# A change to a kernel

A Trainium2 kernel in raw Bass. Each change is traced through the code before it is run; then its result is given, and at the end why.

## The inputs

From the reference program:

~~~python
kernel_name = 'mk_lm_tower_d2_tok_ids768_r4_55d991'
~~~

The reference program's inputs, by name, type and shape:

~~~text
x: int32 [32, 128]
mask_BS_i1_0: int32 [32, 128]
L0_tok_tok_w: float32 [30522, 192]
L0_tok_pos_w: float32 [128, 192]
L0_tok_type_w: float32 [2, 192]
L0_tok_gamma: float32 [192]
L0_tok_beta: float32 [192]
L0_attn_Wq: float32 [192, 192]
L0_attn_Wk: float32 [192, 192]
L0_attn_Wv: float32 [192, 192]
L0_ffn_phi: float32 [64, 16, 192]
L0_ffn_ln_g: float32 [64, 192]
L0_ffn_ln_b: float32 [64, 192]
L0_ffn_w1: float32 [64, 192, 384]
L0_ffn_b1: float32 [64, 384]
L0_ffn_w2: float32 [64, 384, 192]
L0_ffn_b2: float32 [64, 192]
L1_attn_w_qkv: float32 [576, 192]
L1_attn_w_proj: float32 [192, 192]
L1_attn_b_proj: float32 [192]
L1_ffn_router_w: float32 [192, 8]
L1_ffn_w1: float32 [8, 192, 768]
L1_ffn_b1: float32 [8, 768]
L1_ffn_w2: float32 [8, 768, 192]
L1_ffn_b2: float32 [8, 192]
~~~

## The kernel

This version passes the check below. Parts that the changes do not touch are left out, as marked.

~~~python
from contextlib import ExitStack
import concourse.bass as bass
from concourse import mybir
import numpy as np
F32 = mybir.dt.float32
F32R = mybir.dt.float32r
I32 = mybir.dt.int32
ALU = mybir.AluOpType
ACT = mybir.ActivationFunctionType
AX_X = mybir.AxisListType.X
ds = bass.ds
P = 128
NB = 32
D = 192
# ... lines 15 to 17 left out
NE0 = 64
SP_E = 16
NS = NE0 * SP_E
NC = NS // P
H0 = 384
NH = 12
HD = D // NH
NE1 = 8
H1 = 768
CAP = P * NB // NE1
# ... lines 28 to 37 left out
def keep_busy(pe, T, out, n):
    for _ in range(n):
        pe.matmul(out, T["spare"][:, 0:P], T["spare"][:], start=True, stop=True)
# ... lines 41 to 43 left out
class Steps:
    def __init__(self, eng, sem, turn=0, per_turn=0, start=0):
        self.eng, self.sem, self.base, self.n, self.per_turn = eng, sem, turn * per_turn + start, 0, per_turn
    def did(self, ins):
        ins.then_inc(self.sem, 1)
        self.n += 1
        return ins
    def wait(self):
        self.eng.wait_ge(self.sem, self.base + self.n)
    def wait_apart(self):
        wait_apart(self.eng, self.sem, self.base + self.n)
    def link(self, ins):
        self.did(ins)
        self.wait()
# ... lines 58 to 62 left out
class Alloc:
    def __init__(self, nc, ctx):
        self.nc, self.ctx, self.sems = nc, ctx, []
    def sb(self, name, shape, dt=F32):
        return self.ctx.enter_context(self.nc.sbuf_tensor(name, shape, dt))
    def sem(self, name):
        self.sems.append(self.nc.alloc_semaphore(name))
        return self.sems[-1]
# ... lines 71 to 73 left out
def tower_program(nc, ins, out):
    with ExitStack() as ctx:
        al = Alloc(nc, ctx)
        T = {}
# ... lines 78 to 82 left out
        T["bank"] = ctx.enter_context(nc.psum_tensor("bank", [P, 8, 512], F32))
# ... lines 84 to 87 left out
        T["ys"] = nc.dram_tensor("slot_outputs", [NS, NB, D], F32, kind="Internal").ap()
# ... lines 89 to 93 left out
        with ExitStack() as c1:
            small = ExpertLoads(Alloc(nc, c1), al, "e0", NE0, H0, T["xs"].rearrange("s b d -> (s b) d"),
                                ins["w1_0"], ins["b1_0"], ins["w2_0"], (ins["ln_g"], ins["ln_b"]))
            with ExitStack() as c2:
# ... lines 98 to 102 left out
                for n, shape in (("M", [P, 2, D]), ("Wv", [P, 2, D]),
                                 ("causal", [P, P]), ("pos0", [P, D]), ("dtype", [P, D]),
                                 ("maskf", [P, NB]), ("gamma", [P, D]), ("beta", [P, D]),
                                 ("phiT0", [P, NS]), ("phiT1", [P, NS])):
                    T[n] = a2.sb(n, shape)
                T["ids"] = a2.sb("ids", [P, NB], I32)
                T["phi_norm"] = a2.sb("phi_norm", [P, 2, SP_E])
                tower_sems = tower_phase(nc, ins, T, small)
            with ExitStack() as c3:
                early = CombineLoads(Alloc(nc, c3), al, T, ins)
                expert_phase(nc, T, "e0", small, T["ys"].rearrange("s b d -> (s b) d"), ins["b2_0"], ACT.Gelu, al,
                             then=early)
# ... lines 115 to 127 stand in the diff
        self.src, self.w1, self.b1T, self.w2, self.ln = rows, w1, b1T, w2, ln
        self.w1raw = [sb(f"w1raw{u}", [P, 2, hid]) for u in range(2)]
        self.w2s = [sb(f"w2_{u}", [P, self.MT, D]) for u in range(2)]
        self.b1s = sb("b1", [P, self.MT, n_exp])
        self.rows_in, self.w1_in = [sem(f"rows_in{u}") for u in range(2)], [sem(f"w1_in{u}") for u in range(2)]
        self.w2_in, self.small_in = [sem(f"w2_in{u}") for u in range(2)], sem("small_in")
        self.w1_hi_ready, self.w1_split = sem("w1_hi_ready"), sem("w1_split")
        if ln is not None:
            self.sums = [sb(f"slot_sums{u}", [P, 4, 1 + D]) for u in range(2)]
            self.lng, self.lnb = sb("ln_gain", [P, 2, n_exp]), sb("ln_shift", [P, 2, n_exp])
            self.rows = [sb(f"rows{u}", [P, 4, D + DR]) for u in range(2)]
            self.xf = sb("x_full", [P, 2, 512])
            self.xhi = [sb(f"x_hi{u}", [P, 2, 512], F32R) for u in range(2)]
            self.xlo = [sb(f"x_lo{u}", [P, 512], F32R) for u in range(2)]
            self.xst = [sb(f"x_hi_over_lo{u}", [P, 512], F32R) for u in range(2)]
            self.w1hi, self.w1lo = [[sb(f"w1{part}0", [P, 2, hid], F32R)] for part in ("hi", "lo")]
            self.st6, self.mv = sb("ln_stats", [P, 4, 6]), [sb(f"ln_mean_var{u}", [P, 4, 2]) for u in range(2)]
            self.eps_s2 = [sb(f"ln_eps_s2{u}", [P, 4]) for u in range(2)]
            self.ve, self.rs = [[sb(f"{k}{u}", [P, 4]) for u in range(2)] for k in ("ln_var_eps", "ln_rstd")]
            self.var_ready, self.rstd_ready, self.normed = sem("ln_var_ready"), sem("ln_rstd_ready"), sem("rows_normed")
            self.ln_steps, self.norm_steps = sem("ln_steps"), sem("norm_steps")
# ... lines 149 to 156 stand in the diff
    def load_sums(self, sp, n, u):
        sp.dma_start(self.sums[u][:], self.src[ds(n * 512, 512), :].rearrange("(p j) d -> p j d", j=4)
                     ).then_inc(self.rows_in[u], 16)
    def load_rows(self, sp, n, u):
        x = self.src[ds(n * 4 * P, 4 * P), :].rearrange("(p j) d -> p j d", j=4)
        sp.dma_start(self.rows[u][:, :, 0:D], x[:, :, TAG:]).then_inc(self.rows_in[u], 16)
        sp.dma_start(self.rows[u][:, :, D:], x[:, :, TAG + P:TAG + D]).then_inc(self.rows_in[u], 16)
    def load_w1(self, sp, n, u):
        w = self.w1[ds(n, 1), :, :].rearrange("a d h -> (a d) h")
# ... lines 166 to 171 left out
    def load_small(self, sp):
# ... lines 173 to 177 left out
        sp.dma_start(self.b1s[:], self.b1T).then_inc(self.small_in, 16)
    def first_stats(self, dve, u):
        wait_apart(dve, self.rows_in[u], 16)
        st = Steps(dve, self.ln_steps, u, 9)
# ... lines 182 to 188 left out
        st.wait()
# ... lines 190 to 193 left out
    def first_norm(self, dve, u):
# ... lines 195 to 199 left out
        dve.tensor_copy(self.rows[u][:, :, D:], self.rows[u][:, :, P:D]).then_inc(self.normed, 1)
# ... lines 201 to 220 left out
    def first_split(self, dve, minus_upper):
        dve.wait_ge(self.x_hi_ready, 1)
        dve.tensor_tensor(self.xlo[0][:], self.xf[:, 0, :], self.xhi[0][:, 0, :].bitcast(F32), ALU.subtract)
        dve.scalar_tensor_tensor(self.xst[0][:], self.xhi[0][:, 1, :].bitcast(F32), minus_upper[:, 0:1],
                                 self.xf[:, 1, :], ALU.mult, ALU.add).then_inc(self.x_split, 1)
# ... lines 226 to 233 left out
class CombineLoads:
    def __init__(self, sb_of, sem_of, T, ins):
        sb, sem = sb_of.sb, sem_of.sem
        self.T, self.ins = T, ins
        self.lg = [sb(f"slot_logits{u}", [P, NC, P]) for u in range(2)]
        self.nmb = [sb(f"token_neg_max_rows{u}", [P, P]) for u in range(2)]
        self.Wraw = sb("Wqkv", [P, 2, 3 * D])
        self.Whi, self.Wlo = sb("Wqkv_hi", [P, 2, 3 * D], F32R), sb("Wqkv_lo", [P, 2, 3 * D], F32R)
        self.cos, self.sin = sb("rope_cos", [P, 2 * D]), sb("rope_sin", [P, 2 * D])
        self.rank, self.numbers = sb("rank", [P, NE1]), sb("token_numbers", [P, NB])
        self.cT = sb("combineT", [P, NC, P])
        self.W_in, self.tables_in, self.router_in = sem("qkv_weights_in"), sem("attn1_tables_in"), sem("router_in")
        self.lg_in = [sem(f"slot_logits_in{u}") for u in range(2)]
# ... lines 247 to 257 stand in the diff
            sp.wait_ge(self.T["kept_stored"][u], 16 * ((NG * NC // 2 + 2 - u) // 3))
# ... lines 259 to 264 stand in the diff
        sp.dma_start(self.rank[:], ins["rank"].partition_broadcast(P)).then_inc(self.router_in, 16)
        sp.dma_start(self.numbers[:], ins["numbers"]).then_inc(self.router_in, 16)
    def scalar(self, act):
        act.wait_ge(self.W_in, 48)
# ... lines 269 to 274 stand in the diff
                          ).then_inc(self.C_ready, 1)
        dve.wait_ge(self.W_hi_ready, 1)
        dve.tensor_tensor(self.Wlo[:], self.Wraw[:], self.Whi[:].bitcast(F32), ALU.subtract).then_inc(self.W_split, 1)
def tower_phase(nc, ins, T, small):
    with ExitStack() as ctx:
        al = Alloc(nc, ctx)
        sb, sem = al.sb, lambda n: al.sem(f"tower_{n}")
        bank, ident, h, half = T["bank"], T["ident"], T["h"], T["half"]
        ids = T["ids"]
        maski, type0, type1 = sb("maski", [P, NB], I32), sb("type0", [P, D]), sb("type1", [P, D])
# ... lines 285 to 329 left out
        stored = T["sums_stored"]
# ... lines 331 to 359 left out
        with nc.Block() as block:
            @block.sync
            def _(sp):
# ... lines 363 to 380 left out
                def slot(t, s, e, a, x, n0, n1, n2, f):
# ... lines 382 to 386 left out
                    if n2 is not None:
                        g, c = divmod(n2, NC)
                        sp.wait_ge(stage_ready, n2 + 1)
                        sp.dma_start(T["xs"][c * P:(c + 1) * P, g * GB:(g + 1) * GB, :],
                                     stage[:, n2 % 3, :, :]).then_inc(stored[n2 % 3], 16)
                    if t == LAST and s == 2:
                        for g in range(NG - 3, NG):
                            sp.wait_ge(stored[g * NC % 3], 16 * (g * NC // 3 + 1))
# ... lines 395 to 400 left out
            def _(pool):
# ... lines 402 to 406 left out
                def rsqrt(ready, value, out, of, done):
                    pool.wait_ge(ready, value)
                    pool.tensor_tensor(out, of, half[:], ALU.pow).then_inc(done, 1)
# ... lines 410 to 445 left out
            def _(dve):
                st = Steps(dve, vector_steps)
                def norm_stats(g, st6, mv, ve, ready):
# ... lines 449 to 453 left out
                    st.wait()
                    dve.tensor_scalar(ve[:], mv[:, :, 1], EPS, None, ALU.add).then_inc(ready, 1)
                def add_types(e):
# ... lines 457 to 460 left out
                    st.wait()
# ... lines 462 to 464 left out
                def embed(e, s):
# ... lines 466 to 470 left out
                    if s == 1:
# ... lines 472 to 474 left out
                        if e == 0:
                            dve.wait_ge(M_hi_ready, 1)
                            dve.tensor_tensor(Mlo[:], T["M"][:, :, 0:P], Mhi[:].bitcast(F32), ALU.subtract)
                            dve.tensor_tensor(M_rest[:, :, DR:], T["M"][:, :, P:D], M_rest[:, :, 0:DR].bitcast(F32),
                                              ALU.subtract).then_inc(M_split, 1)
                    if s == 2:
                        dve.wait_ge(erstd, 2 * e + 1)
                        st.wait()
# ... lines 483 to 502 left out
                def attn(a, s):
                    if s == 0:
# ... lines 505 to 507 left out
                        dve.scalar_tensor_tensor(xTboth[:], xThi[:, 1, :].bitcast(F32), T["minus_upper"][:, 0:1],
                                                 xT[:, 1, :], ALU.mult, ALU.add).then_inc(xT_split, 1)
# ... lines 510 to 525 left out
                def slot_input(x, s):
# ... lines 527 to 538 left out
                    if s == 3:
                        dve.wait_ge(x_hi_took, 2 * x + 1)
                        dve.tensor_tensor(T["x_lo"][x % 2][:], b5, T["x_hi"][x % 2][:].bitcast(F32),
                                          ALU.subtract).then_inc(x_lo_ready, 1)
                    if s == 4:
                        dve.wait_ge(x_hi_took, 2 * x + 2)
                        dve.scalar_tensor_tensor(T["x_hi_over_lo"][x % 2][:], xhi1[:].bitcast(F32),
                                                 T["minus_upper"][:, 0:1], b5, ALU.mult, ALU.add).then_inc(x_split, 1)
                def running_max(n):
# ... lines 548 to 552 left out
                    if c == 1:
                        past(dve, mT_done, d - 1)
                        so_far = kept_columns(n - 1)
                    else:
                        dve.wait_ge(run_max_ready, run_maxes(n - 1))
                        so_far = group4(rm)
                    dve.tensor_tensor(group4(rm), so_far, kept_columns(n), ALU.max).then_inc(run_max_ready, 1)
# ... lines 560 to 564 left out
                def phi_normed(k):
                    dve.wait_ge(phi_powed, k + 1)
                    phi = T[f"phiT{k}"][:].rearrange("d (n p) -> d n p", p=SP_E)
                    dve.tensor_tensor(phi, phi, T["phi_norm"][:, k:k + 1, :].broadcast_to([P, NE0, SP_E]),
                                      ALU.mult).then_inc(phi_scaled, 1)
                def phi_lo(k):
                    dve.wait_ge(phi_hi_ready, k + 1)
                    dve.tensor_tensor(T[f"phi_lo{k}"][:], T[f"phiT{k}"][:], T[f"phi_hi{k}"][:].bitcast(F32),
                                      ALU.subtract).then_inc(phi_ready, 1)
# ... lines 574 to 627 left out
                dve.memset(zero[:, :, 1:2], float(NB * P)).then_inc(zeroed, 1)
# ... lines 629 to 635 left out
            def _(act):
# ... lines 637 to 690 left out
                def keep_logits(n):
                    if n == 2:
                        act.wait_ge(T["xm_filled"], 16 * NE1 * CAP // (4 * P))
# ... lines 694 to 732 left out
                act.activation(nm_rows[:], b5[0:NB, 0:P], ACT.Copy).then_inc(nm_rows_ready, 1)
            @block.tensor
            def _(pe):
# ... lines 736 to 809 left out
                def turn_max(f):
                    pe.wait_ge(run_max_ready, (f + 1) * (NC - 1))
# ... lines 812 to 879 left out
                pe.transpose(b5[0:NB, 0:P], T["nm"][:], ident[:]).then_inc(nm_turned, 1)
                keep_busy(pe, T, bank[:, 6, :], 4)
        return al
def past(eng, sem, value, wait=None):
    if not isinstance(value, int) or value > 0:
        if wait:
            wait(eng, sem, value)
        else:
            eng.wait_ge(sem, value)
def expert_phase(nc, T, name, L, dst, b2, act_fn, sem_of, routed_to=None, then=None):
    n_exp, hid, MT, src, ln = L.n_exp, L.hid, L.MT, L.src, L.ln
    turns = n_exp // 2
    routed = routed_to is not None
    halves = 2 if routed else 1
    with ExitStack() as ctx:
        sb = lambda n, *a: Alloc(nc, ctx).sb(f"{name}_{n}", *a)
        sem = lambda n: sem_of.sem(f"{name}_{n}")
        bank, ident = T["bank"], T["ident"]
        rows = L.rows
# ... lines 899 to 919 left out
        b2_in, stored = [sem(f"b2_in{u}") for u in range(2)], [sem(f"stored{u}") for u in range(2)]
# ... lines 921 to 931 left out
        def hbank(u, m):
            return bank[:, 2 + (u * MT + m) % 2, :]
# ... lines 934 to 941 left out
        with nc.Block() as block:
            @block.sync
            def _(sp):
# ... lines 945 to 957 left out
                def turn(i):
                    for u in range(2):
# ... lines 960 to 966 left out
                        if not isinstance(n, int) or n + 2 < n_exp:
# ... lines 968 to 971 left out
                if not routed:
                    for k in range(3):
                        sp.wait_ge(T["sums_stored"][k], 16 * ((NG * NC + 2 - k) // 3))
# ... lines 975 to 981 stand in the diff
                    def turn(i):
                        for u in range(2):
                            n = i * 2 + u
                            pool.wait_ge(var_ready, n + 1)
                            past(pool, normed, n - 1)
                            pool.tensor_tensor(rs[u][:], ve[u][:], half[:], ALU.pow).then_inc(rstd_ready, 1)
# ... lines 988 to 993 stand in the diff
                    def turn(i):
                        for u in range(2):
                            n = i * 2 + u
                            for j in range(4):
                                if j % 2 == 0:
                                    wait_apart(pool, gated, 2 * n + j // 2 + 1)
                                pool.indirect_dma_start(
# ... lines 1001 to 1003 left out
                                    oob_is_err=False, compute_op=ALU.add).then_inc(stored[u], 16)
                    each_pair(pool, turn)
                    for u in range(2):
                        pool.wait_ge(stored[u], 64 * turns)
            @block.tensor
            def _(pe):
                def turn_rows(n, u):
                    if ln is not None:
                        pe.wait_ge(normed, n + 1)
                    else:
                        pe.wait_ge(rows_in[u], 32 * (n // 2 + 1) if isinstance(n, int) else (n - u) * 16 + 32)
# ... lines 1015 to 1048 left out
                if routed:
                    idle_bank = bank[:, 7, :]
                    keep_busy(pe, T, idle_bank, 4)
                    turn_rows(0, 0)
                    keep_busy(pe, T, idle_bank, 4)
# ... lines 1054 to 1060 stand in the diff
                    act.dma_start(b2s[u][:], b2[ds(n, 1), :].rearrange("a d -> (a d)").partition_broadcast(P)
                                  ).then_inc(b2_in[u], 16)
                def load_tags(n, u):
# ... lines 1064 to 1083 left out
                def send(n, u):
                    if routed:
                        past(act, gated, 2 * (n - 1))
                        for k in range(2):
                            act.wait_ge(y_added, 2 * n + k + 1)
                            act.activation(stage[u][:, 2 * k:2 * k + 2, :], ysum[u][:, 2 * k:2 * k + 2, :], act_fn
                                           ).then_inc(act_steps, 1)
                    else:
                        act.wait_ge(y_added, n + 1)
                        act.dma_start(dst[ds(n * 512, 512), :].rearrange("(p j) d -> p j d", j=4),
                                      stage[u][:]).then_inc(stored[u], 16)
                def turn(i):
                    for u in range(2):
# ... lines 1097 to 1107 left out
                        if not isinstance(n, int) or n + 1 < n_exp:
                            load_b2(n + 1, 1 - u)
                        if not isinstance(n, int) or n + 2 < n_exp:
                            take_x(n + 2, u)
                load_b2(0, 0)
                act.activation(loaded[:], T["half"][:, 0:1], act_fn)
                if routed:
                    act.wait_ge(small_in, 16)
# ... lines 1116 to 1127 stand in the diff
                    dve.wait_ge(x_hi_ready, n + 1)
                    dve.tensor_tensor(xlo[u][:], xf[:, 0, :], f32(xhi[u][:, 0, :]), ALU.subtract)
                    dve.scalar_tensor_tensor(xst[u][:], f32(xhi[u][:, 1, :]), lo_sign[:, 0:1], xf[:, 1, :],
                                             ALU.mult, ALU.add).then_inc(x_split, 1)
                def w1_lo(n, u):
                    dve.wait_ge(w1_hi_ready, n + 1)
                    dve.tensor_tensor(w1lo[u][:], w1raw[u][:], f32(w1hi[u][:]), ALU.subtract).then_inc(w1_split, 1)
                def slot_stats(n, u):
                    wait_apart(dve, rows_in[u], 16 * (n // 2 + 1) if isinstance(n, int) else (n - u) * 8 + 16)
# ... lines 1137 to 1144 left out
                    st.wait()
                    dve.tensor_tensor(ve[u][:], mv[u][:, :, 1], eps_s2[u][:], ALU.add).then_inc(var_ready, 1)
                def slot_norm(n, u):
# ... lines 1148 to 1153 left out
                    dve.tensor_copy(rows[u][:, :, D:], rows[u][:, :, P:D]).then_inc(normed, 1)
                def turn(i):
                    for u in range(2):
                        n = i * 2 + u
                        if not isinstance(n, int) or n + 1 < n_exp:
                            split_x(n + 1, 1 - u)
                        if not isinstance(n, int) or (2 if routed else 1) <= n + 1 < n_exp:
                            w1_lo(n + 1, 1 - u)
                        if ln is not None and isinstance(n, int) and n == 0:
                            slot_stats(2, 0)
                            slot_norm(2, 0)
                        if ln is not None and (not isinstance(n, int) or n + 3 < n_exp):
                            slot_stats(n + 3, 1 - u)
# ... lines 1167 to 1172 stand in the diff
                        y_in = ybank(u).rearrange("p a (c d) -> p a c d", c=2)
                        for k in range(halves):
                            part = slice(k * (2 // halves), (k + 1) * (2 // halves))
# ... lines 1176 to 1178 left out
                def gate(n, u, i):
                    dve.wait_ge(tags_in[u], 16 * (i + 1))
                    dve.tensor_copy(numbers[u][:], tags[u][:, :, 1:2])
                    for k in range(2):
                        js = slice(2 * k, 2 * k + 2)
                        dve.wait_ge(act_steps, 2 * n + k + 1)
                        dve.tensor_tensor(ysum[u][:, js, :], stage[u][:, js, :],
                                          tags[u][:, js, 0:1].broadcast_to([P, 2, D]), ALU.mult).then_inc(gated, 1)
                if routed:
                    split_x(0, 0)
# ... lines 1189 to 1196 stand in the diff
        sb, sem = al.sb, sem_of.sem
# ... lines 1198 to 1204 stand in the diff
        x4 = sb("x4", [P, D + DR])
        x4hi, x4lo, x4both = sb("x4T_hi", [P, 2 * P], F32R), sb("x4T_lo", [P, P], F32R), sb("x4T_hi_over_lo", [P, P], F32R)
        Wp = early.Wp
        straight, crossed = sb("rope_straight", [P, 2 * D]), sb("rope_crossed", [P, 2 * D])
        qk = sb("qk_padded", [P, 2 * NH, 2 * HD])
        vs = [sb(f"v_by_head{u}", [P, NH, 2 * HD]) for u in range(2)]
# ... lines 1211 to 1221 left out
        limit, so_far_wide = sb("expert_limit", [P, NE1]), sb("counted_so_far", [P, P])
        nlm, lx = sb("router_neg_max", [P, 2]), sb("router_less_max", [P, 2, NE1])
        lex, lsum = sb("router_exp", [P, 2, NE1]), sb("router_sum", [P, 2])
        ranked, first = sb("ranked", [P, 2, NE1]), sb("first", [P, 2])
        onehot_wide, over = sb("onehot", [P, P]), sb("over_limit", [P, 2, NE1])
        onehot, so_far = [w[:, 0:2 * NE1].rearrange("p (j e) -> p j e", e=NE1) for w in (onehot_wide, so_far_wide)]
# ... lines 1228 to 1244 stand in the diff
        router_out = bank[:, 7, 0:2 * P].rearrange("p (j e) -> p j e", e=P)[:, :, 0:NE1]
        counts_out = bank[:, 7, 0:2 * NE1].rearrange("p (j e) -> p j e", e=NE1)
        NPAIR = NB // 2
        def each_turn(turn):
            def batch(b):
                return b if 0 <= b < NB else None
# ... lines 1251 to 1256 left out
        def bank7_free(eng, a, r, z):
            eng.wait_ge(S["S_exp"], 4 * (NB if a is None else a + 1))
            past(eng, S["counts_read"], r if r is not None else z)
            past(eng, S["logits_read"], r if r is not None else z + 1)
        with nc.Block() as block:
            @block.sync
            def _(sp):
                def load_logits(b):
                    past(sp, S["C_exp"], b - 1)
# ... lines 1266 to 1276 stand in the diff
                    if t == NB - 4:
                        large.load_first_weights(sp)
                    if 0 <= t - 4 < NB:
# ... lines 1280 to 1282 left out
                for k in range(3):
                    sp.wait_ge(scattered[k], 32 * ((NPAIR + 2 - k) // 3))
                large.load_rows(sp, 0, 0)
# ... lines 1286 to 1296 stand in the diff
                                       ).then_inc(S[f"ln{k + 4}_rstd"], 1)
                def turn(t, u, n, y, q, a, p, r, z, w):
                    if w is not None:
                        pool.wait_ge(S["placed"], w + 1)
                        pool.wait_ge(S["numbered"], w + 1)
                        for j in range(2):
                            pool.indirect_dma_start(
                                out=T["xm"], out_offset=bass.IndirectOffsetOnAxis(ap=to_i[w % 3][:, j:j + 1], axis=0),
                                in_=x5[w % 3][:, j, :], in_offset=None, bounds_check=NE1 * CAP - 1,
# ... lines 1306 to 1310 left out
                    if t == 1:
                        pool.memset(upto[:], 1.0).then_inc(S["pool_tables"], 1)
                        pool.memset(ones[:], 1.0).then_inc(S["pool_tables"], 1)
                        pool.wait_ge(S["pool_tables"], 2)
                        pool.affine_select(out=upto[:], in_=upto[:], compare_op=ALU.is_ge, fill=0.0, base=0,
                                           pattern=[[1, P]], channel_multiplier=-1).then_inc(S["pool_tables"], 1)
                    if z is not None:
                        if z == 0:
                            pool.wait_ge(router_in, 64)
# ... lines 1320 to 1326 left out
            def _(pe):
                def heads_of(o, c, done):
                    matmuls(pe, o, [
                        (x4hi[:, 0:P], Whi[:, 0, c]), (x4hi[:, 0:P], Wlo[:, 0, c]), (x4lo[:], Whi[:, 0, c]),
                        (x4both[:], Whi[:, 1, c]), (x4both[:], Wlo[:, 1, c])]).then_inc(S[done], 1)
                def turn(t, u, n, y, q, a, p, r, z, w):
                    if t >= NB + 2:
# ... lines 1334 to 1346 stand in the diff
                    if q is not None:
                        if q == 0:
                            pe.wait_ge(S["W_split"], 1)
# ... lines 1350 to 1352 left out
                        heads_of(bank[:, 2, 0:2 * D], slice(0, 2 * D), "qk_done")
# ... lines 1354 to 1367 left out
                    if z is not None:
                        bank7_free(pe, a, r, z)
                        if z == 0:
                            pe.wait_ge(S["pool_tables"], 3)
# ... lines 1372 to 1391 left out
                    if r is not None:
                        if r == 0:
                            pe.wait_ge(router_in, 64)
# ... lines 1395 to 1406 left out
                    if q is not None:
# ... lines 1408 to 1416 left out
                        for g in range(3):
                            gs = slice(g * P, (g + 1) * P)
                            for s in range(4):
                                rows = slice(32 * s, 32 * s + HD)
# ... lines 1421 to 1445 left out
            def _(act):
                def exp_combine(b):
                    act.wait_ge(S["C_ready"], b + 1)
                    past(act, S["Y_done"], b)
                    act.activation(cT[:], lg[b % 2][:], ACT.Exp).then_inc(S["C_exp"], 1)
                def turn(t, u, n, y, q, a, p, r, z, w):
# ... lines 1452 to 1483 left out
                    if a is not None:
                        act.wait_ge(S["einvT_done"], a + 1)
                        past(act, S["o_ready"], a)
# ... lines 1487 to 1493 stand in the diff
                        act.activation(by_halves[:, :, 0:4:3, :],
                                       bank[:, 3, 0:D].rearrange("p (i b d) -> p i b d", b=2, d=HD), ACT.Copy).then_inc(S["v_took"], 1)
                    if t in (NB + 2, NB + 3):
                        k = t - NB - 2
                        act.wait_ge(large.w1_in[k], 48)
                        act.activation(large.w1hi[k][:], large.w1raw[k][:], ACT.Copy).then_inc(large.w1_hi_ready, 1)
                act.wait_ge(S["router_cleared"], 1)
                act.dma_start(rw0[:, 0:NE1], ins["router"][0:P]).then_inc(router_in, 16)
                act.dma_start(rw1[DR:P, 0:NE1], ins["router"][P:D]).then_inc(router_in, 16)
# ... lines 1503 to 1507 left out
            def _(dve):
                st = Steps(dve, steps)
                def less_max(b):
                    dve.wait_ge(lg_in[b % 2], 32 * (b // 2 + 1))
                    dve.tensor_tensor(lg[b % 2][:], lg[b % 2][:], nmb[b % 2][:].unsqueeze(1)
                                      .broadcast_to([P, NC, P]), ALU.add).then_inc(S["C_ready"], 1)
# ... lines 1514 to 1519 left out
                def read_counts(z):
                    dve.wait_ge(S["counted"], z + 1)
                    st.did(dve.tensor_tensor(so_far[:, 0, :], so_far[:, 1, :], onehot[:, 1, :], ALU.add))
                    st.link(dve.tensor_tensor(over[:], counts_out, limit[:].unsqueeze(1).broadcast_to([P, 2, NE1]),
                                              ALU.is_ge))
                    dve.scalar_tensor_tensor(rows8[:], over[:], float(NE1 * CAP), counts_out, ALU.mult, ALU.add
                                             ).then_inc(S["counts_read"], 1)
                def widen():
                    dve.tensor_copy(einv_wide[:, 0, :].rearrange("p (g s d) -> p g s d", g=2, s=4),
                                    einv[:, :, 0:2].rearrange("p s g -> p g s").unsqueeze(3)
                                    .broadcast_to([P, 2, 4, HD]))
# ... lines 1531 to 1536 stand in the diff
                            dve.wait_ge(S["S_done"], 4 * a + 2 * k + 2)
                            dve.tensor_reduce(nmx[:, 2 * k:2 * k + 2, :], bank[:, 4 + 2 * k:6 + 2 * k, 0:3 * P]
                                              .rearrange("p s (g n) -> p s g n", g=3), AX_X, ALU.max,
                                              negate=True).then_inc(S["head_max"], 1)
                    if w is not None:
                        past(dve, scattered[w % 3], 32 * (w // 3))
                        dve.wait_ge(S["counts_read"], w + 1)
                        st.did(dve.tensor_tensor(rows8[:], rows8[:], onehot, ALU.mult))
# ... lines 1545 to 1550 left out
                    if p is not None:
# ... lines 1552 to 1554 left out
                        dve.tensor_tensor(oT[:], head_out, einvT[:], ALU.mult).then_inc(S["o_ready"], 1)
# ... lines 1556 to 1564 left out
                    if w is not None:
                        st.wait()
# ... lines 1567 to 1571 left out
                    if y is not None:
                        dve.wait_ge(S["Y_done"], y + 1)
# ... lines 1574 to 1578 left out
                    if y is not None:
                        dve.wait_ge(steps, inverse)
                        dve.scalar_tensor_tensor(h[:, y, :], bank[:, 0, 0:D], cinv[:, 0:1], h[:, y, :],
                                                 ALU.mult, ALU.add).then_inc(S["h2_ready"], 1)
                    if q is not None:
# ... lines 1584 to 1587 left out
                        if q == 0:
                            dve.wait_ge(tables_in, 48)
                            dve.wait_ge(S["padded"], 1)
# ... lines 1591 to 1640 left out
                    if y is not None:
# ... lines 1642 to 1644 left out
                        dve.scalar_tensor_tensor(x4both[:], x4hi[:, P:2 * P].bitcast(F32), T["minus_upper"][:, 0:1],
                                                 x4T[:, P:2 * P], ALU.mult, ALU.add).then_inc(S["x4_split"], 1)
                    if p is not None:
                        dve.wait_ge(S["ln5_rstd"], p + 1)
                        past(dve, scattered[p // 2 % 3], 32 * (p // 6))
                        dve.tensor_scalar(x5[p // 2 % 3][:, p % 2, TAG:], h[:, p, :], mv[:, 1, 0:1], rs[:, 1:2],
                                          ALU.subtract, ALU.mult).then_inc(S["x5_ready"], 1)
                    if t in (NB + 3, NB + 4):
                        k = t - NB - 3
                        dve.wait_ge(large.w1_hi_ready, k + 1)
                        dve.tensor_tensor(large.w1lo[k][:], large.w1raw[k][:], large.w1hi[k][:].bitcast(F32),
                                          ALU.subtract).then_inc(large.w1_split, 1)
# ... lines 1657 to 1672 stand in the diff
def host_layout(inputs):
    a = {k: np.asarray(v) for k, v in inputs.items()}
    return {
# ... lines 1676 to 1706 left out
def kernel(**inputs):
# ... lines 1708 to 1711 left out
    ins = {n: nc.dram_tensor(f"in_{n}", v.shape, mybir.dt.from_np(v.dtype), kind="ExternalInput").ap()
# ... lines 1713 to 1717 left out
~~~

## The check

Each version is built for the chip and then run in the instruction-level simulator with its race detector on. The run must end, and the outputs must be finite and agree with the reference within bounds. A version can fail by a data race, a semaphore race, a deadlock, NaN or inf, wrong values, a read of memory that it has not written, or a refusal by the build. The simulator fills memory that was never written with NaN and refuses most reads of bytes that still belong to an earlier tile.

## Change 1, to the kernel above

~~~diff
--- before.py
+++ after.py
@@ -115,13 +115,13 @@
                 tower_sems.free_sems()
                 with ExitStack() as c4:
                     large = ExpertLoads(Alloc(nc, c4), al, "e1", NE1, H1, T["xm"], ins["w1_1"], ins["b1_1"],
-                                        ins["w2_1"])
+                                        ins["w2_1"], slots=early.slots)
                     large.xf, large.xhi, large.xlo, large.xst = small.xf, small.xhi, small.xlo, small.xst
                     combine_phase(nc, ins, T, out_rows, early, large, al)
                     expert_phase(nc, T, "e1", large, None, ins["b2_1"], ACT.Gelu_apprx_tanh, al, routed_to=out_rows)
         al.free_sems()
 class ExpertLoads:
-    def __init__(self, sb_of, sem_of, name, n_exp, hid, rows, w1, b1T, w2, ln=None):
+    def __init__(self, sb_of, sem_of, name, n_exp, hid, rows, w1, b1T, w2, ln=None, slots=None):
         sb = lambda n, *a: sb_of.sb(f"{name}_{n}", *a)
         sem = lambda n: sem_of.sem(f"{name}_{n}")
         self.n_exp, self.hid, self.MT = n_exp, hid, hid // P
@@ -149,8 +149,7 @@
             self.turned, self.x_taken = sem("turned"), sem("x_taken")
             self.x_hi_ready, self.x_split = sem("x_hi_ready"), sem("x_split")
         else:
-            self.slots = [sb(f"slot_outputs_then_w1_part{k}", [P, NC * (D + 1)]) for k in range(2)]
-            parts = [w[:, 0:2 * hid].bitcast(F32R).rearrange("p (k h) -> p k h", k=2) for w in self.slots]
+            parts = [w[:, 0:2 * hid].bitcast(F32R).rearrange("p (k h) -> p k h", k=2) for w in slots]
             self.w1hi = [sb("w1hi0", [P, 2, hid], F32R), parts[0]]
             self.w1lo = [sb("w1lo0", [P, 2, hid], F32R), parts[1]]
             self.rows = [sb(f"rows{u}", [P, 4, D + DR]) for u in range(2)]
@@ -247,11 +246,28 @@
         self.W_hi_ready, self.W_split = sem("W_hi_ready"), sem("W_split")
         self.C_ready, self.C_exp = sem("C_ready"), sem("C_exp")
         self.Wp = sb("Wproj_two_parts", [P, 2, D])
+        self.slots = [sb(f"slot_outputs_then_w1_part{k}", [P, NC * (D + 1)]) for k in range(2)]
+        self.ysb = [w[:].rearrange("p (c d) -> p c d", c=NC) for w in self.slots]
+        self.ys_in, self.ones_set = [sem(f"slot_out_in{u}") for u in range(2)], sem("ones_set")
     def load_logits(self, sp, b):
         sp.dma_start(self.lg[b % 2][:], self.T["lg"][b]).then_inc(self.lg_in[b % 2], 16)
         sp.dma_start(self.nmb[b % 2][:], self.T["nm_rows"][b, :].partition_broadcast(P)).then_inc(self.lg_in[b % 2], 16)
-    def sync(self, sp):
+    def load_outputs(self, sp, b, chunks):
+        ys = self.T["ys"][:, b, :].rearrange("(c p) d -> p c d", p=P)
+        sp.dma_start(self.ysb[b % 2][:, chunks, 0:D], ys[:, chunks, :]).then_inc(self.ys_in[b % 2], 16)
+    def first_outputs(self, sp, stored):
+        for u in range(2):
+            sp.wait_ge(stored[u], 16 * (NE0 - NE0 // NC) // 2)
+        for b in range(2):
+            self.load_outputs(sp, b, slice(0, NC - 1))
+    def last_outputs(self, sp):
+        for u in range(2):
+            sp.wait_ge(self.stored[u], 16 * NE0 // 2)
+        for b in range(2):
+            self.load_outputs(sp, b, slice(NC - 1, NC))
+    def sync(self, sp, stored):
         ins = self.ins
+        self.stored = stored
         for k, rows in ((0, slice(0, P)), (1, slice(0, DR)), (1, slice(DR, P))):
             sp.dma_start(self.Wraw[rows, k, :], ins["Wqkv"][0:P] if k == 0 else ins["Wqkv"][P:D]).then_inc(self.W_in, 16)
         for u in range(3):
@@ -259,6 +275,7 @@
         sp.wait_ge(self.T["nm_stored"], 16)
         for b in range(2):
             self.load_logits(sp, b)
+        self.first_outputs(sp, stored)
         sp.dma_start(self.cos[:], ins["cos"]).then_inc(self.tables_in, 16)
         sp.dma_start(self.sin[:], ins["sin"]).then_inc(self.tables_in, 16)
         sp.dma_start(self.Wp[:], ins["Wproj"]).then_inc(self.tables_in, 16)
@@ -269,6 +286,9 @@
         act.activation(self.Whi[:], self.Wraw[:], ACT.Copy).then_inc(self.W_hi_ready, 1)
         act.wait_ge(self.C_ready, 1)
         act.activation(self.cT[:], self.lg[0][:], ACT.Exp).then_inc(self.C_exp, 1)
+    def gpsimd(self, pool):
+        for u in range(2):
+            pool.memset(self.ysb[u][:, :, D:], 1.0).then_inc(self.ones_set, 1)
     def vector(self, dve):
         dve.wait_ge(self.lg_in[0], 32)
         dve.tensor_tensor(self.lg[0][:], self.lg[0][:], self.nmb[0][:].unsqueeze(1).broadcast_to([P, NC, P]), ALU.add
@@ -975,7 +995,7 @@
                     sp.wait_ge(T["xm_filled"], 16 * NE1 * CAP // (4 * P))
                 each_pair(sp, turn)
                 if then is not None:
-                    then.sync(sp)
+                    then.sync(sp, stored)
             if ln is not None:
                 @block.gpsimd
                 def _(pool):
@@ -988,6 +1008,7 @@
                     with pool.Fori(1, turns - 1) as i:
                         turn(i)
                     turn(turns - 1)
+                    then.gpsimd(pool)
             if routed:
                 @block.gpsimd
                 def _(pool):
@@ -1054,7 +1075,7 @@
                     turn_rows(1, 1)
                 each_pair(pe, turn)
                 if not routed:
-                    keep_busy(pe, T, hbank(0, 0), 20)
+                    keep_busy(pe, T, hbank(0, 0), 8)
             @block.scalar
             def _(act):
                 def load_b2(n, u):
@@ -1116,12 +1137,9 @@
                     take_x(0, 0)
                     take_x(1, 1)
                 each_pair(act, turn)
-                send(n_exp - 1, 1)
                 if then is not None:
                     then.scalar(act)
-                if not routed:
-                    for u in range(2):
-                        act.wait_ge(stored[u], 16 * turns)
+                send(n_exp - 1, 1)
             @block.vector
             def _(dve):
                 def split_x(n, u):
@@ -1167,6 +1185,8 @@
                             slot_norm(n + 3, 1 - u)
                         if routed and (not isinstance(n, int) or n > 0):
                             gate(n - 1, 1 - u, i - 1 + u)
+                        if then is not None and isinstance(n, int) and n == n_exp - 1:
+                            then.vector(dve)
                         dve.wait_ge(b2_in[u], 16 * (i + 1))
                         past(dve, stored[u], (64 if routed else 16) * i)
                         y_out = ysum[u][:].rearrange("p (a c) d -> p a c d", a=2)
@@ -1189,8 +1209,6 @@
                 each_pair(dve, turn)
                 if routed:
                     gate(n_exp - 1, 1, turns - 1)
-                if then is not None:
-                    then.vector(dve)
 def combine_phase(nc, ins, T, out, early, large, sem_of):
     with ExitStack() as ctx:
         al = Alloc(nc, ctx)
@@ -1198,7 +1216,7 @@
         bank, ident, h, half = T["bank"], T["ident"], T["h"], T["half"]
         lg, nmb, cT, Whi, Wlo = early.lg, early.nmb, early.cT, early.Whi, early.Wlo
         cos, sin, rank, numbers = early.cos, early.sin, early.rank, early.numbers
-        ysb = [w[:].rearrange("p (c d) -> p c d", c=NC) for w in large.slots]
+        ysb = early.ysb
         cinv = sb("row_inv", [P, 1])
         st6, mv = sb("ln45_stats", [P, 2, 6]), sb("ln45_mean_var", [P, 2, 2])
         ve, rs = sb("ln45_var_eps", [P, 2]), sb("ln45_rstd", [P, 2])
@@ -1228,17 +1246,17 @@
         rows8, row_f = sb("row_by_expert", [P, 2, NE1]), sb("row_of_token", [P, 2])
         to_i = [sb(f"to_i{k}", [P, 2], I32) for k in range(3)]
         tables_in, router_in, lg_in = early.tables_in, early.router_in, early.lg_in
-        ys_in = [sem(f"slot_out_in{u}") for u in range(2)]
+        ys_in = early.ys_in
         out_stored, steps = sem("out_stored"), sem("combine_vector_steps")
         scattered = [sem(f"scattered{k}") for k in range(3)]
         S = {n: sem(n) for n in (
-            "ones_set", "padded", "pool_tables", "router_cleared", "Y_done",
+            "values_padded", "padded", "pool_tables", "router_cleared", "Y_done",
             "h2_ready", "ln4_var", "ln4_rstd", "ln5_var", "ln5_rstd", "x4_ready", "x4T_done", "x4_hi_ready", "x4_split",
             "qk_done", "v_done", "v_took", "rope_ready", "qkT_done", "qk_took",
             "S_done", "head_max", "S_exp", "pT_done", "pT_took", "o_ready", "einv_ready", "head_out_done", "einvT_done", "einvT_took",
             "p_done", "h3_ready", "x5_ready", "x5T_done", "x5T_took", "router_done", "logits_read",
             "router_exped", "chosen", "counted", "counts_read", "placed", "numbered")}
-        S.update(W_split=early.W_split, C_ready=early.C_ready, C_exp=early.C_exp)
+        S.update(ones_set=early.ones_set, W_split=early.W_split, C_ready=early.C_ready, C_exp=early.C_exp)
         head_out, head_inv = bank[:, 1, 0:2 * P], bank[:, 2, 0:2 * P]
         x4T = bank[:, 0, 2 * P:4 * P]
         projected = bank[:, 1, 0:D]
@@ -1266,11 +1284,10 @@
                     early.load_logits(sp, b)
                 def load_outputs(b):
                     past(sp, S["Y_done"], b - 1)
-                    sp.dma_start(ysb[b % 2][:, :, 0:D], T["ys"][:, b, :].rearrange("(c p) d -> p c d", p=P)
-                                 ).then_inc(ys_in[b % 2], 16)
-                load_outputs(0)
+                    early.load_outputs(sp, b, slice(0, NC))
+                early.last_outputs(sp)
                 def turn(t, u, n, y, q, a, p, r, z, w):
-                    if t + 1 < NB:
+                    if 2 <= t + 1 < NB:
                         load_outputs(t + 1)
                     if t + 2 < NB:
                         load_logits(t + 2)
@@ -1286,11 +1303,9 @@
                 sp.wait_ge(out_stored, 16 * NB)
             @block.gpsimd
             def _(pool):
-                for u in range(2):
-                    pool.memset(ysb[u][:, :, D:], 1.0).then_inc(S["ones_set"], 1)
                 pool.memset(qk[:], 0.0).then_inc(S["padded"], 1)
                 for u in range(2):
-                    pool.memset(vs[u][:], 0.0).then_inc(S["ones_set"], 1)
+                    pool.memset(vs[u][:], 0.0).then_inc(S["values_padded"], 1)
                 def rsqrt(k, n):
                     pool.wait_ge(S[f"ln{k + 4}_var"], n + 1)
                     pool.tensor_tensor(rs[:, k:k + 1], ve[:, k:k + 1], half[:, 0:1], ALU.pow
@@ -1334,13 +1349,15 @@
                         keep_busy(pe, T, bank[:, 3, :], 6)
                     if y is not None:
                         if y == 0:
-                            keep_busy(pe, T, bank[:, 6, :], 18)
-                            pe.wait_ge(S["ones_set"], 4)
-                        pe.wait_ge(ys_in[u], 16 * (y // 2 + 1))
+                            keep_busy(pe, T, bank[:, 6, :], 2)
+                            pe.wait_ge(S["ones_set"], 2)
+                        pe.wait_ge(ys_in[u], 16 * (y // 2 + 2) if y > 1 else 16)
                         pe.wait_ge(S["C_exp"], y + 1)
                         past(pe, S["h2_ready"], y)
                         past(pe, S["x4_split"], y)
                         for c in range(NC):
+                            if y < 2 and c == NC - 1:
+                                pe.wait_ge(ys_in[u], 32)
                             last = pe.matmul(bank[:, 0, 0:D + 1], cT[:, c, :], ysb[u][:, c, :],
                                              start=c == 0, stop=c == NC - 1)
                         last.then_inc(S["Y_done"], 1)
@@ -1487,7 +1504,7 @@
                         act.activation(einvT[:], head_inv, ACT.Copy).then_inc(S["einvT_took"], 1)
                     if q is not None:
                         if q == 0:
-                            act.wait_ge(S["ones_set"], 4)
+                            act.wait_ge(S["values_padded"], 4)
                         act.wait_ge(S["v_done"], q + 1)
                         past(act, S["head_out_done"], q - 1)
                         by_halves = vs[1 - u][:].rearrange("p (i b) (e d) -> p i (b e) d", b=2, e=2)
@@ -1531,6 +1548,17 @@
                     dve.tensor_copy(einv_wide[:, 1, :].rearrange("p (s d) -> p s d", s=4),
                                     einv[:, :, 2:3].broadcast_to([P, 4, 2 * HD])).then_inc(S["einv_ready"], 1)
                 def turn(t, u, n, y, q, a, p, r, z, w):
+                    if t == 1:
+                        dve.wait_ge(S["values_padded"], 2)
+                        for k in range(2):
+                            dve.memset(vs[k][:, 8, HD:HD + 1], 1.0).then_inc(S["values_padded"], 1)
+                    if t == 3:
+                        dve.wait_ge(router_in, 64)
+                        dve.tensor_scalar(limit[:], rank[:], float(NE1 + 1), -float(CAP), ALU.subtract, ALU.mult)
+                        st.wait()
+                        st.did(dve.tensor_scalar(so_far[0:1, 0, :], rank[0:1, :], float(NE1), -float(CAP),
+                                                 ALU.subtract, ALU.mult))
+                        st.wait()
                     if a is not None:
                         past(dve, S["S_exp"], 4 * a)
                         for k in range(2):
@@ -1657,16 +1685,7 @@
                 dve.memset(rw0[:], 0.0)
                 dve.memset(rw1[:], 0.0).then_inc(S["router_cleared"], 1)
                 dve.memset(onehot_wide[:], 0.0)
-                dve.wait_ge(S["ones_set"], 4)
-                for u in range(2):
-                    dve.memset(vs[u][:, 8, HD:HD + 1], 1.0)
                 st.did(dve.memset(so_far_wide[:], 0.0))
-                dve.wait_ge(router_in, 64)
-                dve.tensor_scalar(limit[:], rank[:], float(NE1 + 1), -float(CAP), ALU.subtract, ALU.mult)
-                st.wait()
-                st.did(dve.tensor_scalar(so_far[0:1, 0, :], rank[0:1, :], float(NE1), -float(CAP), ALU.subtract,
-                                         ALU.mult))
-                st.wait()
                 each_turn(turn)
 def hidden_bias(b):
     return np.ascontiguousarray(b.reshape(b.shape[0], -1, P).transpose(2, 1, 0))
~~~

### Trace

1. The diff, hunk by hunk.
   - `slots` (two `[P, NC * (D + 1)]` tiles) move from `large` (c4) to `early` (c3) and are passed to `large` as `slots=early.slots`.
   - `ExpertLoads` builds `parts` from the passed `slots`.
   - `CombineLoads` gains `slots`, `ysb`, `ys_in`, `ones_set`, `load_outputs`, `first_outputs`, `last_outputs` and `gpsimd`. `sync` takes `stored`.
   - e0: SP calls `then.sync(sp, stored)`, Pool calls `then.gpsimd(pool)`, and PE's idle matmuls go from 20 to 8.
   - e0, ScalarE: `then.scalar` comes before `send(n_exp - 1, 1)`, and the final wait on `stored` goes.
   - e0, VectorE: `then.vector` moves into the turn with `n == n_exp - 1`.
   - Combine: `ysb`, `ys_in` and `ones_set` come from `early`; `values_padded` is new.
   - Combine, SP: `last_outputs` replaces `load_outputs(0)`, and later loads start at batch 2.
   - Combine, PE and ScalarE: new wait values on `ones_set`, `ys_in` and `values_padded`, and PE's idle matmuls at y == 0 go from 18 to 2; Pool loses the `ysb` memsets, and its `vs` memsets now increment `values_padded`.
   - Combine, VectorE: the `vs` ones move to t == 1, and `limit`/`so_far` to t == 3.

2. Space and names. One slot is 8 * 193 * 4 = 6176 bytes per partition, so e0 carries 12352 more. Combine carries the same sum as before, because `large` loses what `early` gains. The e0 total cannot be formed from the printed lines. `parts` views 0:1536 of 1544 columns, as before. `early` is built before `large`, so `early.slots` exists. `then.sync` sets `self.stored` while e0 is built, before combine calls `last_outputs`. Closed, except for the unseen total.

3. Does `16 * (NE0 - NE0 // NC) // 2` cover chunks 0 to 6? The value is 16 * 56 // 2 = 448, or 28 stores per parity. Chunk c holds slots 128c to 128c+127, which are experts 8c to 8c+7. Chunks 0 to 6 are therefore experts 0 to 55, 28 of each parity. Could a 29th store fill in for an unfinished 28th? VectorE has `past(dve, stored[u], (64 if routed else 16) * i)` before the y add of turn i, and ScalarE waits for `y_added` before its store. Store 28 (counted from 0) is issued only after 448 has arrived, so one store per parity is in flight. Closed. The stores still running write experts 56 and up, rows that `slice(0, NC - 1)` does not read.

4. Can the reordered e0 tail hang? At n = 63 VectorE waits `lg_in[0]` 32. SP issues those loads before `first_outputs`, so the 448 wait does not block them. VectorE increments `C_ready`, then waits for `W_hi_ready`. ScalarE gives that after its last turn, from `W_in` 48, which SP issues at the head of `sync`. Before that point ScalarE needs hidden inputs split in VectorE's turn 62 (`split_x(n + 1, 1 - u)` and `w1_lo(n + 1, 1 - u)`). ScalarE's wait for `C_ready` is met by an increment VectorE makes before its own wait. `send(63)` comes last and needs `y_added` 64, which VectorE reaches after `W_hi_ready`. The inner lines of ScalarE's turn are left out; the printed ones form no cycle.

5. The removed final waits on `stored`. The store of expert 63 may still be reading `stage[1]` when the block closes. Who could overwrite those bytes? The e0 tiles are released, and `large` is allocated next: `w1raw` 12288, `w2` 9216, `b1` 192, `w1hi0` and `w1lo0` 12288, `rows` 8192, in all 42176 bytes. The printed first writes to these are `load_first_weights` at t = NB - 4 and later. SP issues that load after `early.last_outputs(sp)` has waited for 16 * 64 // 2 = 512 on both parities. A `stage` inside that range is safe. Early memsets of combine (`qk`, `vs`, `rw0`) would matter only for a `stage` beyond it, and the e0 allocations are left out. This stays open, with no finding. The DRAM side closes: chunk 7 is read only after 512.

6. The memsets in `gpsimd`. They write column D of each chunk and the loads write 0:D, so bytes are disjoint. SBUF memset on Pool is legal. PE waits `ones_set` 2, the exact number of its increments. Pool reaches them after `var_ready` waits that follow loads ordered after `sums_stored`. Whether another late tower store overlaps `slots` depends on left-out allocations.

7. `values_padded`. Pool gives 2, VectorE waits for 2 at t == 1 and then gives 2 more. ScalarE waits for 4 before writing `vs`. Only Pool's increments can meet VectorE's wait, since VectorE's own come after it. If q == 0 falls in t == 1, VectorE's pair stands at the top of that turn, so nothing hangs. Closed.

8. `limit` and `so_far` at t == 3. `router_in` 64 is rank, numbers and the two router loads, a full total. `so_far_wide` was zeroed with `st.did`, and `st.wait()` precedes the row write. Row t - 4 is stored in turn t, and the pair stage z that reads `limit` comes after router stage r, which follows the h rows. Closed.

9. `ys_in` for y >= 2. y = 2 waits 16 * 3 = 48: two part loads and one whole load. The whole load of batch 2 follows `past(sp, S["Y_done"], 1)`, so both part loads were consumed. y = 30 waits 16 * 17 = 272, and the loads are 2 + 15 = 17. Closed.

10. `ys_in` for y = 0. PE does `pe.wait_ge(ys_in[u], ... else 16)`, then reads chunks 0 to 6, then waits for 32 before chunk 7. The two DMAs on `ys_in[0]` are A from `first_outputs` (chunks 0 to 6) and B from `last_outputs` (chunk 7), each `.then_inc(self.ys_in[b % 2], 16)`. Is A known to be complete when B is issued? Between them SP waits for `stored[u]` at 448 and 512, `xs`-side and table loads are issued, and the combine block begins. No printed SP wait names `ys_in`. `stored` counts e0's stores, not A.

11. Does being on the same queue order A before B? The Trainium skill's DMA page says completion is not FIFO per issuing engine, and warns that with two DMAs in flight on one semaphore a wait can pass on the later one's early increments. It asks for one semaphore per in-flight slot. So a value of 16 may be made of A and B increments together, or of B alone, and PE could read chunks that A has not written. Could PE's wait always precede B's issue? SP issues B as soon as 512 is reached, and nothing holds it until PE has passed its wait for 16. y = 1 on `ys_in[1]` has the same form.

12. Do other waits of the kernel share this form? `W_in` 48, `router_in` 64 and `lg_in` 32 wait for full totals of what may be in flight, and `stored` in e0 is serialized (step 3). The new 16 is the partial wait that stands out.

13. Weighing. Banks, counts of `values_padded` and `ones_set`, and the moved e0 work close. The released `stage` is possible but unseen. The partial wait at 16 is present on every build, since an unordered second DMA increments the same semaphore. In simulated time A probably lands well before B, so values would be right without the detector. The forecast is a semaphore race on `ys_in[0]` at y = 0. The remaining doubt is whether the detector treats the two SP loads as ordered.

Verdict before the run: it fails with a semaphore race (chance of passing: 34 in 100).

### Result

The version failed with a semaphore race.

~~~text
SemaphoreRace: SP (I-6104) increments semaphore 202:slot_out_in0 from 16 to 32 and is not ordered after PE (I-6639)'s wait for it >= 16, which can be met by SP (I-5077) (incremented it to 16) and also by this update: on hardware the wait may pass after either.
~~~

## Trying a fix

Steps 10 and 11 found it: SP I-5077 takes `slot_out_in0` to 16, I-6104 to 32, unordered against PE I-6639's wait for 16. A repair must order `last_outputs` after each first load, for both semaphores; an SP wait there needs no new semaphore.

~~~diff
--- before.py
+++ after.py
@@ -265,4 +265,5 @@
             sp.wait_ge(self.stored[u], 16 * NE0 // 2)
         for b in range(2):
+            sp.wait_ge(self.ys_in[b], 16)
             self.load_outputs(sp, b, slice(NC - 1, NC))
     def sync(self, sp, stored):
~~~

Each chunk 7 load now follows the full 16 of its own first load, so PE's wait for 16 can only mean chunks 0 to 6. Batch 2's load still follows `Y_done`. The new wait cannot hang, because SP issued the first loads earlier and they depend on nothing later. The counts 32 and 48 stay. The remaining risk is a hidden fault: overlap with the released `stage`, or later combine work. Chance of passing: 85 in 100.

The patched version passed the check.

The pass bears out the cause in simulation; the patched version was not run on a chip. The patch cures the fault for both batches. It gives up letting a chunk 7 load overlap its own first load. "A repair must order `last_outputs` after each first load" is too strong: a separate semaphore for the chunk 7 loads, with the waits adjusted, would also do and would keep that overlap.

## Why change 1 failed

An increment that a `>=` wait did not count is safe when it is ordered after that wait, or after the increments that the wait counted. The chunk 7 load was ordered after neither. Before the change each batch had one whole load, and the next load on the same semaphore followed `Y_done` of the earlier batch that used that semaphore, two batches back.

On a chip the fault is real: the Trainium skill's DMA page says that two DMAs in flight on one semaphore can satisfy a wait before the first has landed, and that one queue does not order completion. PE could then multiply stale chunks (not run).

The trace in hindsight. Steps 10 and 11 decided the case and hold in substance, and step 9's counts, 48 and 272, recount correctly. Step 10 is false in a detail: the wait for 448 stands before A in `first_outputs`, so of those two only the wait for 512 lies between A and B, and no printed line issues an `xs` load there; its finding does not rest on this. The closing doubt, whether two loads on SP's queue count as ordered, is settled: the check does not take them as ordered. The patched version still has the slots in `early` (step 2), and it was built, so they fit; it still lacks ScalarE's final waits on `stored` (step 5), and its pass settles that for the simulator only. Steps 2, 4, 5 and 6 rested partly on left-out lines, and said so.

To carry over. When one load is split into two DMAs and the second is issued without a wait for the first, check every wait below the full total on their shared semaphore; for a part that is consumed early, use a semaphore of its own, or issue the second DMA only after the first has landed or after the consumer's wait has passed.
